# A change to a kernel

A Trainium2 kernel in raw Bass. Each change is traced through the code before it is run; then its result is given, and at the end why.

## The inputs

From the reference program:

~~~python
kernel_name = 'mk_vit_tower_d2_tok_img1024_r4_36c0ed'
~~~

The reference program's inputs, by name, type and shape:

~~~text
x: float32 [64, 3, 84, 84]
L0_tok_pixel_masks: float32 [4, 1, 168, 168]
L0_tok_conv_w: float32 [256, 3, 14, 14]
L0_tok_class_emb: float32 [256]
L0_tok_la_ln_q_g: float32 [256]
L0_tok_la_ln_q_b: float32 [256]
L0_tok_la_wq: float32 [256, 256]
L0_tok_la_ln_kv_g: float32 [256]
L0_tok_la_ln_kv_b: float32 [256]
L0_tok_la_wkv: float32 [256, 512]
L0_tok_la_proj_w: float32 [256, 256]
L0_tok_la_proj_b: float32 [256]
L0_tok_ga_ln_q_g: float32 [256]
L0_tok_ga_ln_q_b: float32 [256]
L0_tok_ga_wq: float32 [256, 256]
L0_tok_ga_ln_kv_g: float32 [256]
L0_tok_ga_ln_kv_b: float32 [256]
L0_tok_ga_wkv: float32 [256, 512]
L0_tok_ga_proj_w: float32 [256, 256]
L0_tok_ga_proj_b: float32 [256]
L0_tok_mod_w: float32 [256, 256]
L0_tok_mod_b: float32 [256]
L0_attn_w_attn: float32 [768, 256]
L0_attn_w_proj: float32 [256, 256]
L0_ffn_router: float32 [256, 8]
L0_ffn_experts_gate: float32 [8, 256, 128]
L0_ffn_experts_up: float32 [8, 256, 128]
L0_ffn_experts_down: float32 [8, 128, 256]
L0_ffn_shared_gate: float32 [256, 256]
L0_ffn_shared_up: float32 [256, 256]
L0_ffn_shared_down: float32 [256, 256]
L1_attn_Wq: float32 [256, 256]
L1_attn_Wk: float32 [256, 256]
L1_attn_Wv: float32 [256, 256]
L1_attn_Wo: float32 [256, 256]
L1_ffn_w_gate: float32 [1024, 256]
L1_ffn_w_up: float32 [1024, 256]
L1_ffn_w_down: float32 [256, 1024]
~~~

## The kernel

This version passes the check below. Parts that the changes do not touch are left out, as marked.

~~~python
from contextlib import ExitStack
import numpy as np
import concourse.bass as bass
from concourse import mybir
F32 = mybir.dt.float32
BF16 = mybir.dt.bfloat16
ALU = mybir.AluOpType
ACT = mybir.ActivationFunctionType
AX = mybir.AxisListType
P = 128
C = 256
KC = C // P
NB = 64
T = 5
NTOK = NB * T
# ... lines 16 to 21 left out
LH, LD = 8, 32
# ... lines 23 to 26 left out
INNER = 1024
# ... lines 28 to 30 left out
BLK = [0, 2, 1, 3, 4]
ROWS = [P, P, NB]
NEG = -3.0e38
C_ID, C_FOLD, C_IDX, C_COS, C_SIN, C_END = 0, 128, 192, 200, 264, 328
# ... lines 35 to 37 left out
def tokenizer_steps():
    s = [("conv", i) for i in range(NPATCH + 1)]
    s += [("T", 0), ("abs0", 0), ("conv", 10), ("T", 1), ("kv", 0), ("sumA", 0), ("T", 2), ("kv", 1)]
    beside = {11: [("qT", 0)], 12: [("q", 0)], 14: [("exp", 0)], 15: [("clsT", 0)],
              16: [("gq", 0)], 17: [("aggT", 0)]}
    t = 3
    for i in range(11, NT):
        s += [("conv", i)] + beside.get(i, [])
# ... lines 46 to 49 left out
    beside = {9: [("proj", 0)], 12: [("qT", 1)], 13: [("q", 1)], 14: [("loT", 0)], 15: [("mod", 0)],
              16: [("lnloT", 0)]}
    for i in range(9, NT):
        if i + 3 < NT:
            s += [("T", i + 3)]
        s += [("K", i)] + beside.get(i, [])
    beside = {10: [("exp", 1)]}
# ... lines 57 to 77 stand in the diff
        def sb(name, shape, dt=F32):
            return ctx.enter_context(nc.sbuf_tensor(name, shape, dt))
        def sem(name):
            return ctx.enter_context(nc.semaphore(name))
# ... lines 82 to 85 left out
        bank = [ctx.enter_context(nc.psum_tensor(f"bank{i}", [P, 512], F32)) for i in range(8)]
        cst_sb = sb("cst_sb", [P, C_END])
        ident = cst_sb[:, C_ID:C_ID + P]
        fold = cst_sb[:, C_FOLD:C_FOLD + NB]
# ... lines 90 to 97 left out
        at0p_sb = sb("at0p_sb", [P, KC, C])
        at0w_flat = at0w_sb[:, :, :, :].rearrange("p c a n -> p (c a n)")
        at0p_flat = at0p_sb[:, :, :].rearrange("p c n -> p (c n)")
# ... lines 101 to 114 left out
        sc = sb("sc", [P, NPATCH, LH])
# ... lines 116 to 118 left out
        lo = sb("lo", [P, 2, C])
# ... lines 120 to 124 left out
        G = sb("G", [P, KC, LH])
        gsc = sb("gsc", [LH, 4, NB])
        gsm = sb("gsm", [LH, 4, NB])
        gpt = sb("gpt", [P, 2, LH])
        pgv = sb("pgv", [P, 2, C])
        gfold = sb("gfold", [P, KC, NB])
        clsb = sb("clsb", [NB, C])
# ... lines 132 to 149 left out
        qkv, aprod, y, yT = views(kvb[:, :, :].rearrange("p i n -> p (i n)"), (T, 3 * P), (T, P), (T, P), (KC, NTOK))
        th, act_a = views(lnT[:, :, :, :].rearrange("p i c n -> p (i c n)"), (2, 512), (2, 512))
        ffq_sb, xn, xT = views(pe[:, :, :].rearrange("p i n -> p (i n)"), (3, 2 * INNER, BF16), (3, C), (KC, NTOK))
# ... lines 153 to 157 left out
        S = sb("S", [P, T, HH, T])
# ... lines 159 to 193 left out
        pe_step = {k: sem("pe_" + k) for k in
                   ("conv", "T", "kv", "K", "V", "clsT", "gq", "qT", "q", "aggT", "proj", "loT", "mod",
                    "lnloT", "gv", "gs", "pT", "fold", "cls", "sumA")}
        ev = {k: sem("ev_" + k) for k in
              ("conv", "T", "kv", "clsT", "gq", "qT", "q", "aggT", "proj", "loT", "mod", "lnloT",
               "gs", "pgv", "pT", "fold", "cls", "sumA")}
# ... lines 200 to 203 left out
        gexp, garg = sem("gexp"), sem("garg")
        gp_ready = sem("gp_ready")
# ... lines 206 to 208 left out
        xn_ready = sem("xn_ready")
        xnT_done, xT_ready = sem("xnT_done"), sem("xT_ready")
        qkv_done, qkv_ready = sem("qkv_done"), sem("qkv_ready")
        at_arg, at_exp = sem("at_arg"), sem("at_exp")
        rot_ready, rot_used = sem("rot_ready"), sem("rot_used")
        probs_ready = sem("probs_ready")
        y_ready, yT_done, yT_ready, ao_done = sem("y_ready"), sem("yT_done"), sem("yT_ready"), sem("ao_done")
        h_ready = sem("h_ready")
# ... lines 217 to 232 left out
        STEPS = tokenizer_steps()
        block = ctx.enter_context(nc.Block())
        @block.sync
        def _(sp):
# ... lines 237 to 253 left out
            sp.dma_start(at0p_sb[:, :, :], at0p).then_inc(ld_at0, 16)
# ... lines 255 to 266 left out
            for i, w in enumerate((ffg, ffu, ffd)):
# ... lines 268 to 270 left out
            for s in (0, 2, 1, 3, 4):
                j, half = BLK[s] // 2, BLK[s] % 2
                sp.wait_ge(h_ready, 9 + j + 1)
                sp.dma_start(out[:, s, :], h[half * NB:(half + 1) * NB, j, :]).then_inc(stored, 16)
            sp.wait_ge(stored, 16 * T)
        @block.tensor
        def _(te):
            def mm(o, l, r, c, n):
                return te.matmul(o, l, r, start=(c == 0), stop=(c == n - 1))
            def keep_warm(b, n):
                for _ in range(n):
                    te.matmul(bank[b][:, 0:P], ones[:, :], ones[:, :], start=True, stop=True)
            def turn(o, src, np_):
                for c in range(KC):
                    last = te.transpose(o[:, c, 0:np_], src[0:np_, c * P:(c + 1) * P], ident[0:np_, 0:np_])
                return last
            def chunks(b, n=P):
                return bank[b][:, 0:KC * P].rearrange("p (c n) -> p c n", c=KC)
            def conv(i):
                if i in X_LOADS:
                    te.wait_ge(ld_x[X_LOADS.index(i)], 16)
# ... lines 292 to 299 left out
            def tile_T(i):
# ... lines 301 to 305 left out
                turn(chunks(2 + i % 2), pe[:, i, :], P).then_inc(pe_step["T"], 1)
# ... lines 307 to 321 left out
            def cls_T(_):
# ... lines 323 to 325 left out
                turn(chunks(6), xh[:, 2, :], P).then_inc(pe_step["clsT"], 1)
# ... lines 327 to 333 left out
            def q_T(w):
# ... lines 335 to 337 left out
                turn(chunks(6), xh[:, w, :], P).then_inc(pe_step["qT"], 1)
# ... lines 339 to 350 left out
            def agg_T(w):
                te.wait_ge(agg_ready, w + 1)
                te.wait_ge(ev["lnloT"] if w else ev["clsT"], 1)
                turn(chunks(6), agg[:, :], P).then_inc(pe_step["aggT"], 1)
# ... lines 355 to 362 left out
            def lo_T(w):
                te.wait_ge(ev["proj"], w + 1)
                te.wait_ge(ev["aggT"] if w else ev["qT"], 2)
                turn(chunks(6), lo[:, w, :], P).then_inc(pe_step["loT"], 1)
# ... lines 367 to 372 left out
            def lnlo_T(w):
                te.wait_ge(xh_ready, 4 + w)
                te.wait_ge(ev["loT"], w + 1)
                turn(chunks(6), xh[:, w, :], P).then_inc(pe_step["lnloT"], 1)
            def g_scores(_):
# ... lines 378 to 380 left out
                for c in range(KC):
                    last = mm(bank[1][0:LH, 0:2 * P], G[:, c, :], lnloT[:, c, :, :], c, KC)
                last.then_inc(pe_step["gs"], 1)
            def g_v(_):
                te.wait_ge(ev["kv"], 3 * NPATCH)
                for w in range(2):
                    for c in range(KC):
                        last = mm(bank[4][:, w * C:(w + 1) * C], lnloT[:, c, w, :],
                                  tw[:, c, W_GKV + C:W_GP], c, KC)
                last.then_inc(pe_step["gv"], 1)
            def p_T(_):
# ... lines 392 to 398 stand in the diff
                for c in range(KC):
                    for w in range(2):
                        last = mm(bank[5][:, c * NB:(c + 1) * NB], pgv[:, w, c * P:(c + 1) * P], fold, w, 2)
                last.then_inc(pe_step["fold"], 1)
            def cls_out(_):
                te.wait_ge(ev["fold"], 1)
# ... lines 405 to 415 stand in the diff
                        last = mm(bank[QKV_BANK[layer][s]][hh * NB:(hh + 1) * NB, 0:3 * P], xT[:, c, rows],
                                  w[:, c, hh, :], c, KC)
                last.then_inc(qkv_done, 1)
            def first_T(j):
# ... lines 420 to 427 stand in the diff
                    te.wait_ge(ev["T"], NT)
                if s == 1:
                    te.wait_ge(ev["mod"], 2)
# ... lines 431 to 437 stand in the diff
                te.wait_ge(y_ready, T * layer + ts[-1] + 1)
                if g == 2:
                    te.wait_ge(yT_ready, 3 * layer + 1)
                for i, t in enumerate(ts):
                    last = te.transpose(bank[YT_BANK[layer][g]][:, i * P:(i + 1) * P], y[:, t, :], ident)
                last.then_inc(yT_done, 1)
            def project(layer, j, wp):
                te.wait_ge(yT_ready, 3 * layer + (2 if j < 2 else 3))
                for c in range(KC):
# ... lines 447 to 478 stand in the diff
                last.then_inc(rt_done, 1)
            def coef_T():
                te.wait_ge(c3_ready, 1)
                bankb = bank[3][0:3 * E, 0:P].bitcast(BF16)
                for j in range(2):
                    last = te.transpose(bankb[:, j * P:(j + 1) * P], c3[:, j, :, :].rearrange("p a e -> p (a e)"), identb[:, :])
                last.then_inc(c3T_done, 1)
            def gate_up(i):
# ... lines 487 to 499 stand in the diff
                    for c in range(KC):
                        last = mm(bank[4 + 2 * gu + i % 2][:, 0:NAB], gu_sb[:, m, gu, c, :], xT[:, c, 0:NAB], c, KC)
                last.then_inc(gu_done, 1)
# ... lines 503 to 524 left out
            def class_gate_up(q):
                te.wait_ge(gu_used, NM - 1 + q) if q < 2 else te.wait_ge(cact_ready, q - 1)
                for e in range(2):
                    for c in range(KC):
                        last = mm(bank[4 + q % 2][e * NB:(e + 1) * NB, 0:2 * P], xT[:, c, NAB:NTOK],
                                  gu_sb[:, MOE_ORDER[2 * q + e], :, c, :], c, KC)
                last.then_inc(cgu_done, 1)
            def class_T(q):
                te.wait_ge(chid_ready, q + 1)
                te.transpose(bank[4 + q % 2][:, 2 * P:3 * P], act_a[:, q % 2, NAB:NAB + P], ident).then_inc(chT_done, 1)
            def class_down(q):
                te.wait_ge(cact_ready, q + 1)
                for e in range(2):
                    i = 2 * q + e
# ... lines 539 to 567 stand in the diff
            class_gate_up(1)
            down(NM - 1)
            class_T(0)
            class_T(1)
            class_down(0)
            class_gate_up(2)
            class_down(1)
# ... lines 575 to 584 stand in the diff
            class_down(2)
            class_gate_up(4)
            class_down(3)
            token_qkv(1, 2, at1w_sb)
# ... lines 589 to 595 stand in the diff
            keep_warm(3, 10)
            y_T(1, 0)
            keep_warm(3, 4)
            y_T(1, 1)
            project(1, 0, at1p_sb)
            project(1, 1, at1p_sb)
            keep_warm(3, 6)
            te.wait_ge(h_ready, 8)
            keep_warm(3, 6)
            def grid_T(j):
# ... lines 606 to 608 left out
                turn(chunks(min(6 + j, 7)), xn[:, j, :], ROWS[j]).then_inc(xqT_done, 1)
            def ff_up(k):
# ... lines 611 to 614 left out
                for gu, wq in enumerate((gateq, upq)):
                    for c in range(KC):
                        last = mm(bank[2 * gu + k % 2][0:ROWS[j], :], xqT[:, c, j * P:j * P + ROWS[j]],
                                  wq[:, c, half * 512:(half + 1) * 512], c, KC)
                last.then_inc(fg_done, 1)
            def ff_down(j):
                r = ROWS[j]
                for half in range(2):
                    te.wait_ge(hs_ready, 2 * j + half + 1)
                    if j == 0 and half:
                        te.wait_ge(h_ready, 9)
                    if j:
                        te.wait_ge(hqT_ready, 2 * j - 1 + half)
                    for c in range(NI // 2):
                        k = half * NI // 2 + c
                        last = te.transpose(bank[4 + half][:, c * P:c * P + r], hm[0:r, j % 2, k * P:(k + 1) * P],
                                            ident[0:r, 0:r])
# ... lines 632 to 634 left out
                if j == 2:
                    te.wait_ge(h_ready, 10)
# ... lines 637 to 646 left out
            y_T(1, 2)
            project(1, 2, at1p_sb)
# ... lines 649 to 657 left out
        def _(ac):
            def copy(o, i):
                return ac.activation(o, i, ACT.Copy)
            def chunks(b):
                return bank[b][:, 0:KC * P].rearrange("p (c n) -> p c n", c=KC)
            def affine(o, b, g):
                for c in range(KC):
                    last = ac.activation(o(c), chunks(b)[:, c, :], ACT.Identity,
                                         bias=fc[:, g + 1, c:c + 1], scale=fc[:, g, c:c + 1])
                return last
            def conv(i):
                ac.wait_ge(pe_step["conv"], i + 1)
                copy(pe[:, i, :], bank[i % 2][:, 0:C]).then_inc(ev["conv"], 1)
# ... lines 671 to 677 left out
            def tile_kv(i):
# ... lines 679 to 682 left out
                copy(kvb[:, k:v + 1:v - k, :], bank[4 + i % 2][:, :].rearrange("p (a n) -> p a n", a=2)
                     ).then_inc(ev["kv"], 1)
            def tile_k(i):
                ac.wait_ge(pe_step["K"], i - NPATCH + 1)
                ac.wait_ge(scored, i // 3 - 1)
                copy(kvb[:, i % 6, :], bank[4 + i % 2][:, 0:C]).then_inc(ev["kv"], 1)
            def tile_v(i):
                ac.wait_ge(pe_step["V"], i - NPATCH + 1)
                ac.wait_ge(agg_ready, 1)
                copy(kvb[:, 6 + i - NPATCH, :], bank[4 + (i + NPATCH) % 2][:, 0:C]).then_inc(ev["kv"], 1)
# ... lines 693 to 695 left out
            def cls_q(_):
                ac.wait_ge(pe_step["gq"], 1)
                copy(gq[:, :], bank[7][:, 0:C]).then_inc(ev["gq"], 1)
# ... lines 699 to 711 left out
            def agg_T(w):
                ac.wait_ge(pe_step["aggT"], w + 1)
                copy(aggT[:, :, :], chunks(6)).then_inc(ev["aggT"], 1)
            def lo_T(w):
                ac.wait_ge(pe_step["loT"], w + 1)
                copy(loT[:, :, :], chunks(6)).then_inc(ev["loT"], 1)
# ... lines 718 to 720 left out
            def abs_sums(lots, first):
                for n, (i, src) in enumerate(lots):
# ... lines 723 to 731 left out
            def exp_global(_):
                ac.wait_ge(garg, 1)
                ac.activation(gsc[:, :, :], gsc[:, :, :], ACT.Exp, scale=float(C) ** -0.5).then_inc(gexp, 1)
# ... lines 735 to 744 stand in the diff
            def exp_scores(layer, k):
                part = S[:, 0:4, :, :] if k == 0 else S[:, 4, :, :]
                ac.wait_ge(at_arg, 2 * layer + k + 1)
                ac.activation(part, part, ACT.Exp, scale=wf[:, 0:1] if layer == 0 else HD ** -0.5).then_inc(at_exp, 1)
            def y_T(layer, g):
                ac.wait_ge(yT_done, 3 * layer + g + 1)
                if g == 2:
                    o = yT[:, :, 4 * NB:5 * NB]
                    i = bank[YT_BANK[layer][g]][:, 0:P].rearrange("p (a b) -> p a b", a=2)
                else:
                    o = yT[:, :, 0:4 * NB].rearrange("p a (u v b) -> p u v a b", u=2, v=2)[:, :, g, :, :]
                    i = bank[YT_BANK[layer][g]][:, 0:2 * P].rearrange("p (t a b) -> p t a b", t=2, a=2)
                copy(o, i).then_inc(yT_ready, 1)
# ... lines 758 to 772 stand in the diff
                ac.activation(lg[:, t[0]:t[1], :], lg[:, t[0]:t[1], :], ACT.Exp).then_inc(rt_exp, 1)
            def coef_T():
                ac.wait_ge(c3T_done, 1)
                copy(c3T[:, :], bank[3][0:3 * E, 0:P].bitcast(BF16)).then_inc(c3T_ready, 1)
# ... lines 777 to 785 left out
            def class_T(q):
                ac.wait_ge(chT_done, q + 1)
                if q >= 2:
                    ac.wait_ge(cdn_done, q - 1)
# ... lines 790 to 806 stand in the diff
                k, part = (i - 4) // 2, slice((i % 2) * INNER, (i % 2 + 1) * INNER)
                ac.activation(ffw_sb[:, k, part], ffw_sb[:, k, part], ACT.Copy,
                              scale=winv[:, 2 + k:3 + k]).then_inc(scaledB, 1)
            class_tanh(0)
            class_tanh(1)
            class_T(0)
# ... lines 813 to 821 stand in the diff
            class_tanh(4)
# ... lines 823 to 829 stand in the diff
            y_T(1, 1)
            exp_scores(1, 1)
            ac.activation(junk[:, 0:1], magic[:, 0:1], ACT.Silu).then_inc(abs_done, 1)
            def grid_T(j):
                ac.wait_ge(xqT_done, j + 1)
                ac.activation(xqT[:, :, j * P:j * P + ROWS[j]], chunks(min(6 + j, 7))[:, :, 0:ROWS[j]], ACT.Identity,
                              bias=magic[:, 1:2]).then_inc(xqT_ready, 1)
            def ff_tanh(k):
# ... lines 838 to 842 left out
                r = ROWS[j]
                ac.activation(th[0:r, k % 2, :], bank[k % 2][0:r, :], ACT.Silu,
                              scale=fx[0:r, 3, j:j + 1]).then_inc(fth_ready, 1)
            def ff_grid(j):
                r = ROWS[j]
# ... lines 848 to 851 left out
            def ff_T(j):
                r = ROWS[j]
# ... lines 854 to 864 left out
            y_T(1, 2)
# ... lines 866 to 877 left out
        def _(po):
# ... lines 879 to 889 left out
            def root(key):
                r = ROWS[key[1]] if key[0] in ("at0", "moe", "at1", "ffn") else P
                i = LN[key]
                po.wait_ge(var_ready, i + 1)
                link(po.tensor_scalar(veps[0:r, i:i + 1], mv[0:r, i, 1:2], EPS, None, ALU.add))
                po.tensor_tensor(rstd[0:r, i:i + 1], veps[0:r, i:i + 1], nhalf[0:r, :], ALU.pow).then_inc(rstd_ready, 1)
            def add_patch(i):
# ... lines 897 to 902 left out
                po.tensor_tensor(red[:, w, :], pe[:, i, :], pe[:, i - 1, :] if t == 1 else red[:, w, :],
                                 ALU.add).then_inc(red_added, 1)
            def class_values(layer):
                po.wait_ge(probs_ready, layer + 1)
                v = qkv[:, :, 2 * P:3 * P].rearrange("p s (h d) -> p s h d", d=HD)
                pr = bc(S[:, T - 1, :, :].rearrange("p h s -> p s h"), 3, HD)
                link(po.tensor_tensor(aprod[:, :, :].rearrange("p s (h d) -> p s h d", d=HD), v, pr, ALU.mult))
                for s in range(1, T):
                    last = po.tensor_tensor(y[:, T - 1, :], aprod[:, 0, :] if s == 1 else y[:, T - 1, :], aprod[:, s, :],
                                            ALU.add)
# ... lines 913 to 915 left out
            for key in LN_ORDER:
                if key == ("at1", 0):
                    break
                if key == ("moe", 2):
# ... lines 920 to 925 left out
            for u in range(POOL_INTS):
# ... lines 927 to 929 left out
                link(po.tensor_scalar(w, w, MAGIC, MAGIC + 1.0, ALU.add, ALU.min))
                po.tensor_scalar(ffq_sb[:, k, part], w, MAGIC - 1.0, MAGIC, ALU.max, ALU.subtract).then_inc(intB, 1)
            for j in range(2):
                root(("at1", j))
            def swap_halves(s):
                half = HD // 2
                v = qkv[:, s, 0:2 * P].rearrange("p (g d) -> p g d", d=HD)
# ... lines 937 to 939 left out
                po.wait_ge(qkv_ready, T + s + 1)
# ... lines 941 to 945 left out
            root(("at1", 2))
            for s in range(2, T):
                swap_halves(s)
            for j in range(2):
                root(("ffn", j))
            class_values(1)
            root(("ffn", 2))
        @block.vector
        def _(ve):
# ... lines 955 to 959 left out
            def chunks(b):
                return bank[b][:, 0:KC * P].rearrange("p (c n) -> p c n", c=KC)
            def ln_stats(key, src, r=P):
                i = LN[key]
                link(ve.bn_stats(stats[0:r, i, :], src))
                ve.bn_aggr(mv[0:r, i, :], stats[0:r, i, :]).then_inc(var_ready, 1)
            def ln_norm(key, dst, src, r=P):
                i = LN[key]
                ve.wait_ge(rstd_ready, i + 1)
                return ve.tensor_scalar(dst, src, mv[0:r, i, 0:1], rstd[0:r, i:i + 1], ALU.subtract, ALU.mult)
            def class_row():
                ve.wait_ge(ld_fr, 16)
                ln_stats(("cls", 0), fr[:, R_CLS, :])
                ve.tensor_tensor(clsb[:, :], fr[0:NB, R_CLS, :], fr[0:NB, R_GAP, :], ALU.add)
                ln_norm(("cls", 0), xh[:, 2, :], fr[:, R_CLS, :]).then_inc(xh_ready, 1)
            def stats_tile(i):
                ve.wait_ge(ev["conv"], i + 1)
                ln_stats(("tile", i), pe[:, i, :])
            def norm_tile(i):
                w, t = i // NPATCH, i % NPATCH
                ve.wait_ge(red_added, 8 * w + max(t, 1))
                ln_norm(("tile", i), pe[:, i, :], pe[:, i, :]).then_inc(norm_ready, 1)
            def query_stats(w):
                ve.wait_ge(red_added, 8 * w + 8)
                link(ve.tensor_scalar(red[:, w, :], red[:, w, :], 1.0 / NPATCH, None, ALU.mult))
                ln_stats(("q", w), red[:, w, :])
            def query_norm(w):
                ln_norm(("q", w), xh[:, w, :], red[:, w, :]).then_inc(xh_ready, 1)
            def class_query():
                ve.wait_ge(ev["gq"], 1)
                link(ve.tensor_tensor(gprod[:, :, :], tw[:, :, W_GKV:W_GKV + C], bc(gq[:, :], 1, KC), ALU.mult))
                ve.tensor_reduce(G[:, :, :], gprod[:, :, :].rearrange("p c (h d) -> p c h d", d=LD), AX.X,
                                 ALU.add).then_inc(g_ready, 1)
            def window_scores(g):
# ... lines 994 to 999 left out
                ve.tensor_reduce(sc[:, t0:t0 + 3, :], prod[:, t0:t0 + 3, :].rearrange("p t (h d) -> p t h d", d=LD),
                                 AX.X, ALU.add).then_inc(scored, 1)
# ... lines 1002 to 1015 left out
            def window_values_first():
                ve.tensor_reduce(agg[:, :], prod[:, :, :].rearrange("p t f -> p f t"), AX.X, ALU.add
                                 ).then_inc(agg_ready, 1)
                ve.wait_ge(agg_ready, 1)
            def window_values_second():
# ... lines 1021 to 1025 left out
                link(ve.tensor_reduce(agg[:, :], prod[:, 0:6, :].rearrange("p t f -> p f t"), AX.X, ALU.add))
                for t in range(6, NPATCH):
                    ve.wait_ge(ev["kv"], 2 * NPATCH + t + 1)
                    link(weigh(t, t + 1))
                    last = ve.tensor_tensor(agg[:, :], agg[:, :], prod[:, t, :], ALU.add)
# ... lines 1031 to 1033 left out
            def local_add(w):
                link(ve.tensor_tensor(red[:, w, :], red[:, w, :], fr[:, R_LAP, :], ALU.add))
                ve.wait_ge(pe_step["proj"], w + 1)
                ve.tensor_tensor(lo[:, w, :], bank[7][:, 0:C], red[:, w, :], ALU.add).then_inc(ev["proj"], 1)
                ve.wait_ge(ev["proj"], w + 1)
                ln_stats(("lo", w), lo[:, w, :])
            def local_norm(w):
                ve.wait_ge(pe_step["qT"], w + 1)
                ln_norm(("lo", w), xh[:, w, :], lo[:, w, :]).then_inc(xh_ready, 1)
            def trunk_rows(w):
                ve.wait_ge(pe_step["mod"], w + 1)
                ve.tensor_tensor(h[:, w, :], bank[7][:, 0:C], fr[:, R_MOD, :], ALU.add).then_inc(ev["mod"], 1)
                ve.wait_ge(ev["mod"], w + 1)
                ln_stats(("at0", w), h[:, w, :])
            def trunk_norm(w):
                if w == 0:
                    ve.wait_ge(pe_step["T"], NT)
                ln_norm(("at0", w), xn[:, w, :], h[:, w, :]).then_inc(xn_ready, 1)
            def scales_a():
                ve.wait_ge(pe_step["sumA"], 1)
                for i, w in enumerate((at0w_sb.shape, at0p_sb.shape)):
# ... lines 1055 to 1060 left out
            def clipped_integers(o, w, top):
                link(ve.tensor_scalar(w, w, MAGIC, MAGIC + top, ALU.add, ALU.min))
                return ve.tensor_scalar(o, w, MAGIC - top, MAGIC, ALU.max, ALU.subtract)
            def integers_a():
                for i, w in enumerate((at0w_flat, at0p_flat)):
                    link(ve.tensor_scalar(w, w, winv[:, i:i + 1], MAGIC, ALU.mult, ALU.add))
# ... lines 1067 to 1107 left out
            def rotate(s):
                v = qkv[:, s, 0:2 * P].rearrange("p (g d) -> p g d", d=HD)
# ... lines 1110 to 1112 left out
                ve.tensor_tensor(v, v, rot[:, s % 2, :, :], ALU.add).then_inc(rot_used, 1)
                ve.wait_ge(rot_used, s)
            def score(layer, n, t):
                ve.wait_ge(qkv_ready, T * layer + n)
                if layer == 1 and t:
                    rotate(t)
                link(ve.tensor_tensor(aprod[:, 0:t + 1, :], qkv[:, 0:t + 1, P:2 * P],
                                      bc(qkv[:, t, 0:P], 1, t + 1), ALU.mult))
                link(ve.tensor_reduce(S[:, t, :, 0:t + 1].rearrange("p h s -> p s h"),
                                      aprod[:, 0:t + 1, :].rearrange("p s (h d) -> p s h d", d=HD), AX.X, ALU.add))
# ... lines 1123 to 1126 left out
            def softmax_shift(k):
                rows, m = softmax_part(k)
                link(ve.tensor_reduce(m, rows, AX.X, ALU.max))
                ve.tensor_tensor(rows, rows, bc(m, 2, T), ALU.subtract).then_inc(at_arg, 1)
            def softmax_divide(layer, k):
                rows, m = softmax_part(k)
                ve.wait_ge(at_exp, 2 * layer + k + 1)
                link(ve.tensor_reduce(m, rows, AX.X, ALU.add))
                link(ve.reciprocal(m, m))
                return ve.tensor_tensor(rows, rows, bc(m, 2, T), ALU.mult)
            def values(layer, t):
                v = qkv[:, 0:t + 1, 2 * P:3 * P].rearrange("p s (h d) -> p s h d", d=HD)
                pr = bc(S[:, t, :, 0:t + 1].rearrange("p h s -> p s h"), 3, HD)
                link(ve.tensor_tensor(aprod[:, 0:t + 1, :].rearrange("p s (h d) -> p s h d", d=HD), v, pr, ALU.mult))
                ve.tensor_reduce(y[:, t, :], aprod[:, 0:t + 1, :].rearrange("p s f -> p f s"), AX.X, ALU.add
                                 ).then_inc(y_ready, 1)
                ve.wait_ge(y_ready, T * layer + t + 1)
            def add_attention(layer, j):
                r = ROWS[j]
                ve.wait_ge(ao_done, 3 * layer + j + 1)
                ve.scalar_tensor_tensor(h[0:r, j, :], bank[AO_BANK[layer][j]][0:r, 0:C],
                                        wf[0:r, 1:2] if layer == 0 else 1.0,
                                        h[0:r, j, :], ALU.mult, ALU.add).then_inc(h_ready, 1)
                ve.wait_ge(h_ready, 6 * layer + j + 1)
                ln_stats(("ffn" if layer else "moe", j), h[0:r, j, :], r)
# ... lines 1152 to 1154 left out
            ve.wait_ge(pe_step["gs"], 1)
            link(ve.tensor_copy(gsc[:, :, :], bank[1][0:LH, 0:2 * P].rearrange("h (s b) -> h s b", s=4)))
            link(ve.tensor_reduce(gsm[:, 0, :], by_image, AX.X, ALU.max))
            ve.tensor_tensor(gsc[:, :, :], gsc[:, :, :], bc(gsm[:, 0, :], 1, 4), ALU.subtract).then_inc(garg, 1)
            score(0, 1, 0)
            link(ve.tensor_copy(identb[:, :], ident))
            score(0, 3, 1)
            score(0, 3, 2)
            score(0, 4, 3)
            softmax_shift(0)
# ... lines 1165 to 1193 stand in the diff
                n = j1 - j0
                idx = bc(cst_sb[:, C_IDX:C_IDX + E], 1, n)
                lgp = lg[:, j0:j1, :]
                prob, left, is_max, rank, pick = (rt[:, i, j0:j1] for i in range(5))
                m, z, best = (rs[:, i, j0:j1] for i in range(3))
                def shift():
# ... lines 1200 to 1206 left out
                def probabilities():
                    ve.wait_ge(rt_exp, part + 1)
                    link(ve.tensor_reduce(z, lgp, AX.X, ALU.add))
                    link(ve.reciprocal(z, z))
                    link(ve.tensor_tensor(prob, lgp, bc(z, 2, E), ALU.mult))
                def choose(k):
                    src = left if k else prob
                    link(ve.tensor_reduce(m, src, AX.X, ALU.max))
                    link(ve.tensor_tensor(is_max, src, bc(m, 2, E), ALU.is_ge))
                    link(ve.tensor_tensor(rank, is_max, idx, ALU.mult))
                    link(ve.tensor_reduce(best, rank, AX.X, ALU.max))
                    if k == 0:
                        link(ve.tensor_tensor(pick, idx, bc(best, 2, E), ALU.is_equal))
                        link(ve.scalar_tensor_tensor(left, pick, -2.0, prob, ALU.mult, ALU.add))
                    else:
                        link(ve.tensor_tensor(rank, idx, bc(best, 2, E), ALU.is_equal))
                        link(ve.tensor_tensor(pick, pick, rank, ALU.add))
                        link(ve.tensor_tensor(prob, prob, pick, ALU.mult))
# ... lines 1225 to 1232 left out
                def halves():
                    for e in range(2):
                        rows_ = slice(e * NB, (e + 1) * NB)
# ... lines 1236 to 1238 left out
                return shift, probabilities, choose, halves if part else split
            def expert(i):
                a = act_a[:, i % 2, 0:NAB]
                ve.wait_ge(th_ready, i + 1)
                link(ve.scalar_tensor_tensor(a, th[:, i % 2, 0:NAB], 1.0, bank[4 + i % 2][:, 0:NAB], ALU.add, ALU.mult))
                ve.scalar_tensor_tensor(a, a, 0.5, bank[6 + i % 2][:, 0:NAB], ALU.mult, ALU.mult).then_inc(gu_used, 1)
                ve.wait_ge(gu_used, i + 1)
                if i >= 2:
                    ve.wait_ge(dn_done, i - 1)
                    ve.wait_ge(coef_done, i - 1)
                    if i == 2:
                        link(ve.tensor_scalar(wsc[:, 2:5], bank[3][:, 384:387], 1.0 / (C * INNER), 1e-5,
                                              ALU.mult, ALU.max))
                        ve.reciprocal(winv[:, 2:5], wsc[:, 2:5]).then_inc(scB_ready, 1)
                    ve.tensor_tensor(act_m[:, i % 2, 0:NAB], a, bank[3][:, 0:NAB], ALU.mult).then_inc(act_ready, 1)
                else:
                    ve.tensor_copy(act_m[:, i % 2, 0:NAB], a).then_inc(act_ready, 1)
            def class_expert(q):
# ... lines 1257 to 1260 left out
                link(ve.scalar_tensor_tensor(a, th[:, q % 2, NAB:NAB + P], 1.0, b[:, 0:P], ALU.add, ALU.mult))
                ve.scalar_tensor_tensor(a, a, cc[:, q - 1:q] if q else 0.5, b[:, P:2 * P], ALU.mult, ALU.mult
                                        ).then_inc(chid_ready, 1)
            def clear_scores():
                ve.wait_ge(y_ready, T)
                link(ve.memset(S[:, :, :, :], NEG))
            def integers_b(u):
                k, part = u // 2, slice((u % 2) * INNER, (u % 2 + 1) * INNER)
                ve.wait_ge(scaledB, u + 1)
                clipped_integers(ffq_sb[:, k, part], ffw_sb[:, k, part], 1.0).then_inc(intB, 1)
            def add_experts(j):
                r = ROWS[j]
                ve.wait_ge(acc_done, j + 1)
                ve.tensor_tensor(h[0:r, j, :], bank[j][0:r, 0:C], h[0:r, j, :], ALU.add).then_inc(h_ready, 1)
                ve.wait_ge(h_ready, 3 + j + 1)
                ln_stats(("at1", j), h[0:r, j, :], r)
            def attention_norm(j):
                r = ROWS[j]
# ... lines 1279 to 1299 stand in the diff
                    part()
            class_expert(0)
            ve.wait_ge(cc_ready, 1)
            class_expert(1)
            add_experts(0)
            add_experts(1)
# ... lines 1306 to 1311 stand in the diff
            score(1, 1, 0)
            score(1, 2, 1)
            class_expert(4)
            integers_b(5)
            add_experts(2)
            attention_norm(2)
            score(1, 3, 2)
            score(1, 4, 3)
            softmax_shift(0)
            link(softmax_divide(1, 0))
            for t in range(4):
                values(1, t)
            score(1, 5, 4)
            softmax_shift(1)
            add_attention(1, 0)
            add_attention(1, 1)
            softmax_divide(1, 1).then_inc(probs_ready, 1)
            amax, sx, unit, gscale, least, hsize, sh, fo = (fx[:, i] for i in range(8))
            def grid_tokens(j0, j1):
                cols = slice(j0, j1)
                for j in range(j0, j1):
                    r = ROWS[j]
                    ln_norm(("ffn", j), xn[0:r, j, :], h[0:r, j, :], r).then_inc(xn_ready, 1)
                for j in range(j0, j1):
                    r = ROWS[j]
                    ve.wait_ge(xn_ready, 9 + j + 1)
                    last = ve.tensor_reduce(amax[0:r, j:j + 1], xn[0:r, j, :], AX.X, ALU.max, apply_absolute_value=True)
# ... lines 1339 to 1341 left out
                for j in range(j0, j1):
                    r = ROWS[j]
                    ve.tensor_scalar(xn[0:r, j, :], xn[0:r, j, :], sx[0:r, j:j + 1], MAGIC, ALU.mult, ALU.add
# ... lines 1345 to 1352 left out
            def ff_act(k):
                j, half = k // 2, k % 2
                r = ROWS[j]
# ... lines 1356 to 1365 left out
            def ff_scale(j):
                r = ROWS[j]
# ... lines 1368 to 1372 left out
            def ff_out(j):
                r = ROWS[j]
                ve.wait_ge(fd_done, j + 1)
                ve.scalar_tensor_tensor(h[0:r, j, :], bank[6 + j % 2][0:r, 0:C], fo[0:r, j:j + 1], h[0:r, j, :],
                                        ALU.mult, ALU.add).then_inc(h_ready, 1)
# ... lines 1378 to 1383 left out
            add_attention(1, 2)
# ... lines 1385 to 1394 left out
def kernel(**inputs):
# ... lines 1396 to 1401 left out
    xk = a["x"].reshape(NB, 3, 2, 3, 14, 2, 3, 14).transpose(1, 4, 7, 5, 3, 6, 2, 0).reshape(CONV_K, NT * P)
# ... lines 1403 to 1410 left out
    def halves(w):
        return rows(w.T.reshape(C, 3, 2, P).transpose(0, 2, 1, 3).reshape(C, 6 * P)).reshape(P, KC, 2, 3 * P)
    at1 = np.concatenate([a["L1_attn_Wq"], a["L1_attn_Wk"], a["L1_attn_Wv"]])
# ... lines 1414 to 1420 left out
    cst[:, C_FOLD:C_FOLD + NB] = np.tile(np.eye(NB), (2, 1))
# ... lines 1422 to 1429 left out
    ins = {"xk": xk, "cw": cw, "cst": cst, "sel": sel, "fcols": fcols, "frows": frows, "tokw": tokw,
           "at0w": halves(a["L0_attn_w_attn"]), "at0p": rows(a["L0_attn_w_proj"].T), "router": rows(a["L0_ffn_router"]),
           "moe_gu": moe_gu, "moe_d": moe_d, "at1w": halves(at1), "at1p": rows(a["L1_attn_Wo"].T),
# ... lines 1433 to 1436 left out
    for name, v in ins.items():
        v = np.ascontiguousarray(v)
        arrays[f"in_{name}"] = v
        args.append(nc.dram_tensor(f"in_{name}", v.shape, mybir.dt.from_np(v.dtype), kind="ExternalInput").ap())
    out = nc.dram_tensor("out_0", (NB, T, C), F32, kind="ExternalOutput").ap()
# ... lines 1442 to 1444 left out
~~~

## The check

Each version is built for the chip and then run in the instruction-level simulator with its race detector on. The run must end, and the outputs must be finite and agree with the reference within bounds. A version can fail by a data race, a semaphore race, a deadlock, NaN or inf, wrong values, a read of memory that it has not written, or a refusal by the build. The simulator fills memory that was never written with NaN and refuses most reads of bytes that still belong to an earlier tile.

## Change 1, to the kernel above

~~~diff
--- before.py
+++ after.py
@@ -57,21 +57,24 @@
     for i in range(9, NT):
         s += [("V", i)] + beside.get(i, [])
     s += [("xT", 0), ("qkv", 0), ("aggT", 1), ("proj", 1), ("qkv", 2), ("loT", 1), ("mod", 1), ("lnloT", 1),
-          ("gs", 0), ("xT", 1), ("gexp", 0), ("qkv", 1), ("qkv", 3), ("gv", 0), ("exp4", 0), ("absB", 0), ("pT", 0),
-          ("yT", 0), ("fold", 0), ("cls", 0), ("yT", 1), ("ao", 0), ("ao", 1), ("absB", 1), ("xT", 2), ("qkv", 4)]
+          ("gs", 0), ("xT", 1), ("gexp", 0), ("qkv", 1), ("qkv", 3), ("gv", 0), ("exp4", 0), ("absB", 0),
+          ("yT", 0), ("yT", 1), ("absB", 1), ("pT", 0), ("ao", 0), ("ao", 1), ("fold", 0), ("cls", 0)]
     return s
 LN_ORDER = ([("tile", i) for i in range(9)] + [("q", 0)] + [("tile", i) for i in range(9, 14)] + [("cls", 0)]
-            + [("tile", i) for i in range(14, 18)] + [("q", 1), ("lo", 0), ("at0", 0), ("lo", 1), ("at0", 1), ("at0", 2)]
-            + [(n, j) for n in ("moe", "at1", "ffn") for j in range(3)])
+            + [("tile", i) for i in range(14, 18)] + [("q", 1), ("lo", 0), ("at0", 0), ("lo", 1), ("at0", 1)]
+            + [("moe", 0), ("moe", 1), ("at0", 2), ("moe", 2)] + [(n, j) for n in ("at1", "ffn") for j in range(3)])
 LN = {k: i for i, k in enumerate(LN_ORDER)}
 NLN = len(LN_ORDER)
+TRUNK_NORMS = ("at0", "moe", "at1", "ffn")
+XN = {k: i for i, k in enumerate(k for k in LN_ORDER if k[0] in TRUNK_NORMS)}
 POOL_INTS = 2
 NAB = 2 * P
 MOE_ORDER = [8, 9] + list(range(E))
-XT_BANK = [(0, 0, 0), (0, 1, 3)]
-QKV_BANK = [(3, 7, 2, 6, 3), (6, 7, 0, 1, 2)]
+FIRST_QKV = (0, 2, 1, 3, 4)
+XT_BANK = {"at0": (0, 0, 0), "moe": (0, 1, 2), "at1": (0, 1, 3)}
+QKV_BANK = [(3, 7, 2, 6, 2), (6, 7, 0, 1, 2)]
 YT_BANK = [(0, 1, 2), (4, 5, 4)]
-AO_BANK = [(4, 5, 2), (6, 7, 5)]
+AO_BANK = [(7, 6, 2), (6, 7, 5)]
 def vit_tower(nc, xk, cw, cst, sel_in, fcols, frows, tokw, at0w, at0p, router, moe_gu, moe_d,
               at1w, at1p, ffg, ffu, ffd, out):
     with ExitStack() as ctx:
@@ -392,7 +395,7 @@
                 te.wait_ge(gp_ready, 1)
                 gs = gsc[:, :, :].rearrange("h (w a) b -> h w (a b)", w=2)
                 for w in range(2):
-                    last = te.transpose(bank[1][:, w * LH:(w + 1) * LH], gs[:, w, :], ident[0:LH, 0:LH])
+                    last = te.transpose(bank[1][:, 2 * P + w * LH:2 * P + (w + 1) * LH], gs[:, w, :], ident[0:LH, 0:LH])
                 last.then_inc(pe_step["pT"], 1)
             def fold_halves(_):
                 te.wait_ge(ev["pgv"], 1)
@@ -405,11 +408,11 @@
                 for c in range(KC):
                     last = mm(bank[5][0:NB, C:2 * C], gfold[:, c, :], tw[:, c, W_GP:W_END], c, KC)
                 last.then_inc(pe_step["cls"], 1)
-            def tokens_T(n, j, b):
-                te.wait_ge(xn_ready, 3 * n + j + 1)
-                turn(chunks(b), xn[:, j, :], ROWS[j]).then_inc(xnT_done, 1)
+            def tokens_T(n, j):
+                te.wait_ge(xn_ready, XN[n, j] + 1)
+                turn(chunks(XT_BANK[n][j]), xn[:, j, :], ROWS[j]).then_inc(xnT_done, 1)
             def token_qkv(layer, s, w):
-                te.wait_ge(xT_ready, 6 * layer + BLK[s] // 2 + 1)
+                te.wait_ge(xT_ready, XN[("at0", "at1")[layer], BLK[s] // 2] + 1)
                 rows = slice(BLK[s] * NB, (BLK[s] + 1) * NB)
                 for hh in range(2):
                     for c in range(KC):
@@ -420,8 +423,8 @@
                 if j == 0:
                     te.wait_ge(ev["conv"], NT)
                 else:
-                    te.wait_ge(xT_ready, j)
-                tokens_T(0, j, XT_BANK[0][j])
+                    te.wait_ge(xT_ready, 1)
+                tokens_T("at0", j)
             def first_qkv(s):
                 if s == 0:
                     te.wait_ge(intA, 2)
@@ -431,7 +434,7 @@
                 if s == 3:
                     te.wait_ge(ev["lnloT"], 2)
                 if s == 4:
-                    te.wait_ge(qkv_ready, 1)
+                    te.wait_ge(qkv_ready, 2)
                 token_qkv(0, s, at0w_sb)
             def y_T(layer, g):
                 ts = (2 * g, 2 * g + 1)[0:1 if g == 2 else 2]
@@ -447,32 +450,30 @@
                     last = mm(bank[AO_BANK[layer][j]][0:ROWS[j], 0:C], yT[:, c, j * P:j * P + ROWS[j]],
                               wp[:, c, :], c, KC)
                 last.then_inc(ao_done, 1)
-            def first_project(j):
-                if j:
-                    te.wait_ge(ev["cls"], 1)
-                project(0, j, at0p_sb)
             run = {"conv": conv, "T": tile_T, "kv": tile_kv, "K": tile_k, "V": tile_v, "clsT": cls_T, "gq": cls_q,
                    "qT": q_T, "q": q_mm, "sumA": sum_a, "aggT": agg_T, "proj": proj, "loT": lo_T, "mod": mod,
                    "lnloT": lnlo_T, "gs": g_scores, "gv": g_v, "pT": p_T, "fold": fold_halves, "cls": cls_out,
-                   "xT": first_T, "qkv": first_qkv, "yT": lambda g: y_T(0, g), "ao": first_project}
+                   "xT": first_T, "qkv": first_qkv, "yT": lambda g: y_T(0, g), "ao": lambda j: project(0, j, at0p_sb)}
             te.wait_ge(consts_ready, 5)
             keep_warm(2, 8)
             for kind, i in STEPS:
                 if kind in run:
                     run[kind](i)
                 if kind == "gv":
-                    keep_warm(0, 14)
-            keep_warm(2, 6)
+                    keep_warm(0, 8)
+                    te.wait_ge(at_exp, 1)
+                    keep_warm(0, 8)
+                if kind == "yT":
+                    keep_warm(2, 4)
+            keep_warm(2, 4)
             def route_logits(part):
                 if part == 0:
                     te.wait_ge(ld_rt, 16)
-                    te.wait_ge(qkv_ready, T)
                     for j in range(2):
-                        te.wait_ge(xT_ready, 3 + j + 1)
                         for c in range(KC):
                             last = mm(bank[3][:, j * E:(j + 1) * E], xT[:, c, j * P:(j + 1) * P], router_sb[:, c, :], c, KC)
                 else:
-                    te.wait_ge(xT_ready, 6)
+                    te.wait_ge(xT_ready, XN["moe", 2] + 1)
                     for e in range(2):
                         for c in range(KC):
                             last = mm(bank[2][e * NB:(e + 1) * NB, 0:E], xT[:, c, NAB:NTOK], router_sb[:, c, :], c, KC)
@@ -487,13 +488,15 @@
                 m = MOE_ORDER[i]
                 if i == 0:
                     te.wait_ge(ld_gu[0], 16)
-                    te.wait_ge(xT_ready, 5)
+                    te.wait_ge(xT_ready, XN["moe", 1] + 1)
+                if i == 1:
+                    te.wait_ge(ev["cls"], 1)
                 if i == 2:
                     te.wait_ge(ld_gu[1], 16)
                 if i == 6:
                     te.wait_ge(ld_gu[2], 16)
                 if i < 2:
-                    te.wait_ge(h_ready, i + 1)
+                    te.wait_ge(h_ready, 2)
                 else:
                     te.wait_ge(gu_used, i - 1)
                 for gu in range(2):
@@ -539,29 +542,33 @@
                     last = mm(bank[2][0:NB, 0:C], act_m[:, q % 2, NAB + e * NB:NAB + (e + 1) * NB],
                               dn_sb[:, MOE_ORDER[i], :], i, NM)
                 last.then_inc(acc_done if q == NM // 2 - 1 else cdn_done, 1)
-            tokens_T(1, 0, 0)
-            tokens_T(1, 1, 1)
+            tokens_T("moe", 0)
+            tokens_T("moe", 1)
             gate_up(0)
             route_logits(0)
+            first_T(2)
             gate_up(1)
+            first_qkv(4)
             gate_up(2)
             down(0)
             gate_up(3)
-            y_T(0, 2)
             down(1)
             te.wait_ge(ld_sel, 16)
             te.wait_ge(consts_ready, 5)
             coef_T()
-            project(0, 2, at0p_sb)
             coef_rows(2)
             for i in range(4, NM):
                 gate_up(i)
                 if i == 5:
-                    tokens_T(1, 2, 2)
-                if i == 6:
+                    y_T(0, 2)
+                if i == 7:
+                    tokens_T("moe", 2)
+                if i == 8:
                     route_logits(1)
                 coef_rows(i - 1)
                 down(i - 2)
+                if i == 5:
+                    project(0, 2, at0p_sb)
             class_gate_up(0)
             coef_rows(NM - 1)
             down(NM - 2)
@@ -575,10 +582,10 @@
             class_gate_up(3)
             te.wait_ge(ld_at1, 32)
             te.wait_ge(h_ready, 4)
-            tokens_T(2, 0, XT_BANK[1][0])
+            tokens_T("at1", 0)
             class_T(2)
             te.wait_ge(h_ready, 5)
-            tokens_T(2, 1, XT_BANK[1][1])
+            tokens_T("at1", 1)
             class_T(3)
             token_qkv(1, 0, at1w_sb)
             token_qkv(1, 1, at1w_sb)
@@ -589,7 +596,7 @@
             class_T(4)
             token_qkv(1, 3, at1w_sb)
             class_down(4)
-            tokens_T(2, 2, XT_BANK[1][2])
+            tokens_T("at1", 2)
             token_qkv(1, 4, at1w_sb)
             keep_warm(3, 10)
             te.wait_ge(at_exp, 3)
@@ -735,10 +742,10 @@
             def fold_halves(_):
                 ac.wait_ge(pe_step["fold"], 1)
                 copy(gfold[:, :, :], bank[5][:, 0:KC * NB].rearrange("p (c n) -> p c n", c=KC)).then_inc(ev["fold"], 1)
-            def tokens_T(n, j, b):
-                ac.wait_ge(xnT_done, 3 * n + j + 1)
+            def tokens_T(n, j):
+                ac.wait_ge(xnT_done, XN[n, j] + 1)
                 r = ROWS[j]
-                copy(xT[:, :, j * P:j * P + r], chunks(b)[:, :, 0:r]).then_inc(xT_ready, 1)
+                copy(xT[:, :, j * P:j * P + r], chunks(XT_BANK[n][j])[:, :, 0:r]).then_inc(xT_ready, 1)
             def token_qkv(layer, n, s):
                 ac.wait_ge(qkv_done, T * layer + n + 1)
                 copy(qkv[:, s, :], bank[QKV_BANK[layer][s]][:, 0:3 * P]).then_inc(qkv_ready, 1)
@@ -758,15 +765,14 @@
             run = {"conv": conv, "T": tile_T, "kv": tile_kv, "K": tile_k, "V": tile_v, "clsT": cls_T, "gq": cls_q,
                    "qT": q_T, "q": q_mm, "abs0": abs_a, "absB": abs_b, "aggT": agg_T, "loT": lo_T,
                    "lnloT": lnlo_T, "gexp": exp_global, "exp": exp_local, "fold": fold_halves, "exp4": lambda _: exp_scores(0, 0),
-                   "xT": lambda j: tokens_T(0, j, XT_BANK[0][j]),
+                   "xT": lambda j: tokens_T("at0", j),
                    "yT": lambda g: y_T(0, g),
-                   "qkv": lambda s: token_qkv(0, [i for k, i in STEPS if k == "qkv"].index(s), s)}
+                   "qkv": lambda s: token_qkv(0, FIRST_QKV.index(s), s)}
             for kind, i in STEPS:
                 if kind in run:
                     run[kind](i)
-            tokens_T(1, 0, 0)
-            tokens_T(1, 1, 1)
-            exp_scores(0, 1)
+            tokens_T("moe", 0)
+            tokens_T("moe", 1)
             def route_exp(part):
                 t = ((0, 2), (2, 3))[part]
                 ac.wait_ge(rt_arg, part + 1)
@@ -790,17 +796,21 @@
                 copy(act_m[:, q % 2, NAB:NAB + P], bank[4 + q % 2][:, 2 * P:3 * P]).then_inc(cact_ready, 1)
             gate_tanh(0)
             route_exp(0)
+            tokens_T("at0", 2)
             gate_tanh(1)
+            token_qkv(0, 4, 4)
             abs_b(2)
             gate_tanh(2)
-            y_T(0, 2)
             gate_tanh(3)
             coef_T()
+            exp_scores(0, 1)
             for i in range(4, NM):
                 gate_tanh(i)
                 if i == 5:
-                    tokens_T(1, 2, 2)
+                    y_T(0, 2)
                 if i == 7:
+                    tokens_T("moe", 2)
+                if i == 8:
                     route_exp(1)
                 if i == 4:
                     ac.wait_ge(scB_ready, 1)
@@ -813,9 +823,9 @@
             class_T(1)
             class_tanh(2)
             class_tanh(3)
-            tokens_T(2, 0, XT_BANK[1][0])
+            tokens_T("at1", 0)
             class_T(2)
-            tokens_T(2, 1, XT_BANK[1][1])
+            tokens_T("at1", 1)
             class_T(3)
             token_qkv(1, 0, 0)
             token_qkv(1, 1, 1)
@@ -823,7 +833,7 @@
             token_qkv(1, 2, 2)
             class_T(4)
             token_qkv(1, 3, 3)
-            tokens_T(2, 2, XT_BANK[1][2])
+            tokens_T("at1", 2)
             exp_scores(1, 0)
             token_qkv(1, 4, 4)
             y_T(1, 0)
@@ -1165,29 +1175,22 @@
             ve.wait_ge(gexp, 1)
             link(ve.tensor_reduce(gsm[:, 1, :], by_image, AX.X, ALU.add))
             link(softmax_divide(0, 0))
+            for t in range(4):
+                values(0, t)
             link(ve.reciprocal(gsm[:, 2, :], gsm[:, 1, :]))
             ve.tensor_tensor(gsc[:, :, :], gsc[:, :, :], bc(gsm[:, 2, :], 1, 4), ALU.mult).then_inc(gp_ready, 1)
-            values(0, 0)
-            values(0, 1)
             ve.wait_ge(pe_step["pT"], 1)
-            ve.tensor_copy(gpt[:, :, :], bank[1][:, 0:2 * LH].rearrange("p (w h) -> p w h", w=2)).then_inc(ev["pT"], 1)
+            ve.tensor_copy(gpt[:, :, :], bank[1][:, 2 * P:2 * P + 2 * LH].rearrange("p (w h) -> p w h", w=2)).then_inc(ev["pT"], 1)
             ve.wait_ge(ev["pT"], 1)
             ve.wait_ge(pe_step["gv"], 1)
             ve.tensor_tensor(pgv[:, :, :].rearrange("p w (h d) -> p w h d", d=LD),
                              bank[4][:, :].rearrange("p (w h d) -> p w h d", w=2, d=LD),
                              bc(gpt[:, :, :], 3, LD), ALU.mult).then_inc(ev["pgv"], 1)
-            values(0, 2)
-            values(0, 3)
-            ve.wait_ge(pe_step["cls"], 1)
-            ve.tensor_tensor(h[0:NB, 2, :], bank[5][0:NB, C:2 * C], clsb[:, :], ALU.add).then_inc(ev["cls"], 1)
-            ve.wait_ge(ev["cls"], 1)
-            ln_stats(("at0", 2), h[0:NB, 2, :], NB)
             add_attention(0, 0)
-            ln_norm(("at0", 2), xn[0:NB, 2, :], h[0:NB, 2, :], NB).then_inc(xn_ready, 1)
             add_attention(0, 1)
             def expert_norm(j):
                 r = ROWS[j]
-                ve.wait_ge(xnT_done, j + 1)
+                ve.wait_ge(xnT_done, XN["at0", j] + 1)
                 ln_norm(("moe", j), xn[0:r, j, :], h[0:r, j, :], r).then_inc(xn_ready, 1)
             def route(part):
                 j0, j1 = ((0, 2), (2, 3))[part]
@@ -1279,21 +1282,25 @@
                 ln_norm(("at1", j), xn[0:r, j, :], h[0:r, j, :], r).then_inc(xn_ready, 1)
             expert_norm(0)
             expert_norm(1)
-            score(0, 5, 4)
-            softmax_shift(1)
+            ve.wait_ge(pe_step["cls"], 1)
+            ve.tensor_tensor(h[0:NB, 2, :], bank[5][0:NB, C:2 * C], clsb[:, :], ALU.add).then_inc(ev["cls"], 1)
+            ve.wait_ge(ev["cls"], 1)
+            ln_stats(("at0", 2), h[0:NB, 2, :], NB)
+            ln_norm(("at0", 2), xn[0:NB, 2, :], h[0:NB, 2, :], NB).then_inc(xn_ready, 1)
             expert(0)
             shift, probabilities, choose, split = route(0)
             shift()
-            softmax_divide(0, 1).then_inc(probs_ready, 1)
+            expert(1)
             probabilities()
-            expert(1)
             choose(0)
             choose(1)
             split()
+            score(0, 5, 4)
+            softmax_shift(1)
             shift, probabilities, choose, halves = route(1)
-            beside = {2: [lambda: add_attention(0, 2)], 3: [lambda: expert_norm(2), clear_scores],
-                      6: [shift], 7: [probabilities, lambda: choose(0)], 8: [lambda: choose(1), halves],
-                      9: [lambda: integers_b(2)]}
+            beside = {2: [lambda: softmax_divide(0, 1).then_inc(probs_ready, 1)],
+                      5: [lambda: add_attention(0, 2)], 6: [lambda: expert_norm(2), clear_scores],
+                      7: [shift], 8: [probabilities, lambda: choose(0)], 9: [lambda: choose(1), halves]}
             for i in range(2, NM):
                 expert(i)
                 for part in beside.get(i, []):
@@ -1306,6 +1313,7 @@
             attention_norm(0)
             attention_norm(1)
             class_expert(2)
+            integers_b(2)
             class_expert(3)
             integers_b(3)
             integers_b(4)
~~~

### Trace

1. Hunks in order.
- STEPS tail: `xT 2` and `qkv 4` leave; `yT 0`, `yT 1` come before `pT`; `ao` comes before `fold` and `cls`.
- LN_ORDER: `moe 0`, `moe 1` now precede `at0 2`; a new map `XN` is added.
- Banks: XT_BANK becomes a dict; QKV s=4 moves from bank 3 to 2; AO_BANK[0] becomes (7, 6, 2).
- pT goes to bank 1, columns 256:272.
- tokens_T (tensor and scalar queues) and the tensor queue's token_qkv wait through `XN`; first_T waits `xT_ready, 1`; first_qkv(4) waits `qkv_ready, 2`; first_project goes.
- keep_warm placement changes and a wait on `at_exp` is added; route_logits drops `qkv_ready` and `xT_ready` waits.
- gate_up: i==1 waits `ev["cls"]`; i<2 waits `h_ready, 2`.
- Tensor tail: first_T(2), first_qkv(4) sit among the gate_ups; y_T(0, 2) and project(0, 2) at i==5; moe 2 transpose at i==7; route_logits(1) at i==8.
- Scalar tail: matching moves; exp_scores(0, 1) follows coef_T.
- Vector: values 0..3 come early, class row after expert_norm(1), score(0, 5, 4) after split(); `beside` is rekeyed to 2, 5, 6, 7, 8, 9; integers_b(2) moves later.

2. XN numbering: at0 0→0, at0 1→1, moe 0→2, moe 1→3, at0 2→4, moe 2→5, at1→6..8, ffn→9..11. The vector queue raises `xn_ready` in that order: trunk_norm 0 and 1, expert_norm 0 and 1, the class row, expert_norm(2). The tensor queue transposes, and the scalar queue copies, in the same order. The grid's `xn_ready, 9 + j + 1` still fits. The Pool roots follow LN_ORDER, which matches the order of ln_stats. The maps agree.

3. Bank 2 for qkv s=4. Does it overwrite s=2 before its copy? FIRST_QKV is (0, 2, 1, 3, 4), so `te.wait_ge(qkv_ready, 2)` covers s=0 and s=2. The next writer is y_T(0, 2), whose `y_ready` 5 follows probs_ready and score(0, 5, 4), which waited `qkv_ready` 5. Closed.

4. Bank 0 for at0 2. It held moe 0. gate_up(0) has waited `xT_ready, XN["moe", 1] + 1` = 4 by then, so moe 0's copy is over. down(0) comes after first_qkv(4), whose wait is `xT_ready` 5, so the class copy is over too. That same 4 covers the xT rows that route_logits(0) reads without its old wait.

5. Banks 7 and 6 for ao. They held qkv s=1 and s=3. project waits `yT_ready` 2, which follows `y_ready` 4, hence the scores that waited `qkv_ready` 3 and 4. gate_up(0) uses banks 4 and 6, gate_up(1) banks 5 and 7: `h_ready, 2` covers both ao reads, fold's `ev["pgv"]` wait covers bank 4, and `ev["cls"]` covers bank 5.

6. Bank 1: pT against yT1. yT1 writes columns 0:256 and the scalar copy raises `yT_ready` to 2. pT then waits only `te.wait_ge(gp_ready, 1)`, raised by the vector queue after values(0, 3) without regard to the scalar copy. The `yT_ready` 2 wait comes in `ao`, after pT. So a tensor write to columns 256:272 can meet a scalar read of columns 0:256 in one bank. The bytes are disjoint, but the Trainium skill's PSUM page counts a collision per bank × quadrant, disjoint columns included. It is a possible conflict, dependent on schedule and on how fine the detector's check is.

7. Queue order up to i==4. Vector: class row, expert(0), shift, expert(1), probabilities, choose, split, score, softmax_shift(1), expert(2). Scalar: gate_tanh(0), route_exp(0), at0 2, gate_tanh(1), qkv 4, and so on. first_T(2) needs `xn_ready` 5, raised before expert(0). coef_T needs c3_ready from split(), which needs rt_exp. exp_scores(0, 1) needs `at_arg` 2, raised before expert(2). No cycle so far.

8. i==5. gate_up(5) waits `gu_used` 4, from expert(3). y_T(0, 2) waits `y_ready` 5: softmax_divide(0, 1) runs in beside[2], then class_values on Pool (its increment is among the left-out lines). project(0, 2) comes after down(3); add_attention(0, 2) runs in beside[5]. expert(5) needs `coef_done` 4.

9. Which call gives which `coef_done`? The body of coef_rows is left out. Its calls are printed: coef_rows(2), then `coef_rows(i - 1)` for i = 4..9, then coef_rows(NM - 1). NM is MOE_ORDER's length, 10 with E=8, so eight calls stand for 2..9. expert(i) waits `ve.wait_ge(coef_done, i - 1)`, 1 to 8 for i = 2..9. One increment per call fits exactly, and expert(i) multiplies by `bank[3][:, 0:NAB]`, the row of expert i. So coef_rows(5), called at i==6, gives 4, and coef_rows(6), called at i==7, gives 5.

10. i==7 on the tensor queue: gate_up(7) waits `gu_used` 6, met by expert(5). Next is `tokens_T("moe", 2)`, which waits `xn_ready, XN[n, j] + 1` = 6. Only afterwards comes `coef_rows(i - 1)` = coef_rows(6).

11. Who raises `xn_ready` to 6? The first five are listed in step 2; the sixth is expert_norm(2), now `6: [lambda: expert_norm(2), clear_scores]`. The loop runs `expert(i)` before its parts, so expert(6) must first pass `coef_done` 5. That is coef_rows(6), queued behind the blocked transpose. Tensor waits for vector and vector for tensor.

12. Could another line break this circle? The printed increments of `xn_ready` after the fifth are expert_norm(2), attention_norm and grid_tokens, all on the vector queue after that point. The previous version had the transpose at i==5 and expert_norm(2) in beside[3]: expert(3) needs `coef_done` 2, coef_rows(3), issued at i==4. The gap of two has become a gap of one.

13. Remaining places. At i==8, route_logits(1) waits `xT_ready` 6; its reader `shift` is in beside[7], and no tensor wait before coef_rows(7) depends on expert(7). integers_b(2) moves later with its own `scaledB` wait. The scalar queue would stall at moe 2 with the other two.

14. Weighing: the bank 1 overlap of step 6 is met earlier in the run but needs a particular schedule and a bank-wide check. The circle in steps 10 and 11 follows from queue order and semaphore counts on every schedule. The forecast is a deadlock at the moe 2 transpose, with a bank conflict as the lesser possibility.

Verdict before the run: it deadlocks (chance of passing: 5 in 100).

### Result

The version failed with a data race.

~~~text
PsumBankConflict: PSUM bank conflict (core 0): PE WRITE(bank1) and the earlier Activation READ(bank1) both use PSUM bank 1, partitions 0-31, and nothing orders them: the earlier instruction is Activation instruction #113 and engine PE is only synchronized with Activation instructions through #110.
Prior Instruction I-1198 : ACT Activation wait:S[yT_done]>=2 out=[dt.float32@kvb_set+3264:[[3840, 128], [128, 2], [320, 2], [1, 64]]] in=[dt.float32@bank1_set:[[512, 128], [1, 256]], 0, 1, 0] func=ActivationFunctionType.Copy  update:S[yT_ready]++1
Current Instruction I-541 :  PE Matmult wait:S[gp_ready]>=1 out=[dt.float32@bank1_set+256:[[512, 128], [1, 8]]] in=[dt.float32@cst_sb_set:[[328, 8], [1, 8]], dt.float32@gsc_set:[[256, 8], [1, 128]]] start_tensor_calc=True stop_tensor_calc=True is_transpose=True tile_size=(32, 128) tile_position=(0, 0) 
~~~

## Trying a fix

Step 6 found it: I-1198 is yT 1's copy from `bank1`, Activation #113, while I-541 is pT's write after `gp_ready` 1, synchronized only through #110. pT needs `yT_ready` 2. Steps 10 and 11's circle also needs cutting: `expert_norm(2)` moves into `beside[5]`.

~~~diff
--- before.py
+++ after.py
@@ -394,4 +394,5 @@
             def p_T(_):
                 te.wait_ge(gp_ready, 1)
+                te.wait_ge(yT_ready, 2)
                 gs = gsc[:, :, :].rearrange("h (w a) b -> h w (a b)", w=2)
                 for w in range(2):
@@ -1300,5 +1301,5 @@
             shift, probabilities, choose, halves = route(1)
             beside = {2: [lambda: softmax_divide(0, 1).then_inc(probs_ready, 1)],
-                      5: [lambda: add_attention(0, 2)], 6: [lambda: expert_norm(2), clear_scores],
+                      5: [lambda: add_attention(0, 2), lambda: expert_norm(2)], 6: [clear_scores],
                       7: [shift], 8: [probabilities, lambda: choose(0)], 9: [lambda: choose(1), halves]}
             for i in range(2, NM):
~~~

The scalar copy that gives `yT_ready` 2 depends only on earlier tensor work, so the wait closes bank 1 without a circle. `xn_ready` 6 now precedes expert(6), hence does not need coef_rows(6). project(0, 2) ends iteration 5 and supplies the vector queue; the Pool root of moe 2 should follow class_values(0). The main risk is an ordering inside left-out coefficient, router or Pool lines, which the first conflict may have hidden. Chance of passing: 77 in 100.

The patched version passed the check.

The pass confirms that the two edits together clear the check; the patched version was not run on a chip. The wait cures the bank conflict and gives up pT's overlap with ACT's copy. The forecast's "depends only on earlier tensor work" is false: ACT also passes `garg` 1 and `at_arg` 1 from the vector queue, both raised before `gp_ready`. Moving `expert_norm(2)` was not tested alone, and the Pool order rested on left-out lines.

## Why change 1 failed

The deciding rule is that of the Trainium skill's PSUM page and of the message alike: two engines on one bank × quadrant must be ordered, disjoint columns or not. Moving pT to columns 256:272 keeps its bytes apart from those of yT 1, but does not order the two accesses.

Before the change pT preceded `y_T(0, 1)`, which needed `y_ready` 4 from `values(0, 3)`. That came after the vector queue's read of pT's bank.

On a chip the overlap depends on timing; when it happens, the Trainium skill gives `PSUM_COLLISION` and mostly wrong reads.

The trace in hindsight. Step 6 found the exact pair, but its last sentence already called the conflict "dependent on schedule and on how fine the detector's check is", the same error that step 14 repeats. Step 14 went wrong: "needs a particular schedule and a bank-wide check". It treated missing order as a matter of timing, though a race detector asks whether anything orders the pair. It also left the bank-wide check open, although step 6 had just cited bank × quadrant. pT comes long before the gate_up loop, so this fault is met first.

The deadlock of steps 10 and 11 was not shown by a run. It stands on the printed lines, with the count of one per `coef_rows` call inferred, since its body is left out. The patched version does not have this circle: `expert_norm(2)` follows expert(5), so the moe 2 transpose at i==7 no longer depends on expert(6).

To carry over. When a reorder changes which accesses of two different engines follow each other on one PSUM bank and quadrant, find the wait or chain of waits that orders them, whatever the columns and whether they read or write. Rank an unordered pair by where it stands in the program, not by how likely the overlap seems.
